# A change to a kernel

A Trainium2 kernel in Tile. Each change is traced through the code before it is run; then its result is given, and at the end why.

## The inputs

From the reference program:

~~~python
kernel_name = 'mk_conv_seq_d4_conv_nhwc256_015a15'
~~~

The reference program's inputs, by name, type and shape:

~~~text
x: float32 [4, 64, 256, 256]
L0_conv_z: float32 [1, 256, 33]
L0_conv_Xw1: float32 [33, 64]
L0_conv_Xb1: float32 [64]
L0_conv_Xw2: float32 [64, 64]
L0_conv_Xb2: float32 [64]
L0_conv_Xw3: float32 [64, 64]
L0_conv_Xb3: float32 [64]
L0_conv_Xwo: float32 [64, 64]
L0_conv_Xfreq: float32 [1, 64]
L0_conv_Yw1: float32 [33, 64]
L0_conv_Yb1: float32 [64]
L0_conv_Yw2: float32 [64, 64]
L0_conv_Yb2: float32 [64]
L0_conv_Yw3: float32 [64, 64]
L0_conv_Yb3: float32 [64]
L0_conv_Ywo: float32 [64, 64]
L0_conv_Yfreq: float32 [1, 64]
L0_conv_bias: float32 [64]
L1_conv_z: float32 [1, 256, 33]
L1_conv_Xw1: float32 [33, 64]
L1_conv_Xb1: float32 [64]
L1_conv_Xw2: float32 [64, 64]
L1_conv_Xb2: float32 [64]
L1_conv_Xw3: float32 [64, 64]
L1_conv_Xb3: float32 [64]
L1_conv_Xwo: float32 [64, 64]
L1_conv_Xfreq: float32 [1, 64]
L1_conv_Yw1: float32 [33, 64]
L1_conv_Yb1: float32 [64]
L1_conv_Yw2: float32 [64, 64]
L1_conv_Yb2: float32 [64]
L1_conv_Yw3: float32 [64, 64]
L1_conv_Yb3: float32 [64]
L1_conv_Ywo: float32 [64, 64]
L1_conv_Yfreq: float32 [1, 64]
L1_conv_bias: float32 [64]
L2_conv_v: float32 [2, 1, 1, 256, 256]
L2_conv_conv_w: float32 [2, 64, 64]
L2_conv_tau: float32 [2, 1, 1, 256, 256]
L3_conv_z: float32 [1, 256, 33]
L3_conv_Xw1: float32 [33, 64]
L3_conv_Xb1: float32 [64]
L3_conv_Xw2: float32 [64, 64]
L3_conv_Xb2: float32 [64]
L3_conv_Xw3: float32 [64, 64]
L3_conv_Xb3: float32 [64]
L3_conv_Xwo: float32 [64, 64]
L3_conv_Xfreq: float32 [1, 64]
L3_conv_Yw1: float32 [33, 64]
L3_conv_Yb1: float32 [64]
L3_conv_Yw2: float32 [64, 64]
L3_conv_Yb2: float32 [64]
L3_conv_Yw3: float32 [64, 64]
L3_conv_Yb3: float32 [64]
L3_conv_Ywo: float32 [64, 64]
L3_conv_Yfreq: float32 [1, 64]
L3_conv_bias: float32 [64]
~~~

## The kernel

This version passes the check below.

~~~python
import math
import numpy as np
import concourse.bass as bass
import concourse.tile as tile
from concourse import mybir
from concourse._compat import with_exitstack
F32 = mybir.dt.float32
F32R = mybir.dt.float32r
AF = mybir.ActivationFunctionType
ALU = mybir.AluOpType
PSUM = bass.MemoryType.PSUM
DRAM = bass.MemoryType.DRAM
B, C, S, EMB, ORD = 4, 64, 256, 33, 64
P = 128
ROW = S + P
GT = 4
BUFS = {"res": 1, "y": 3, "co": 2}
INV_2PI = float(np.float32(1.0 / (2.0 * math.pi)))
MAGIC = float(1.5 * 2.0**23)
C1 = 6.28125
C2 = 2028.0 / 2.0**20
C3 = float(np.float32(2.0 * math.pi - C1 - C2))
PI_IN = float(np.nextafter(np.float32(math.pi), np.float32(0)))
def ap(t, offset, dims):
    return bass.AP(tensor=t.tensor, offset=t.offset + offset, ap=dims)
@with_exitstack
def conv_seq_kernel(ctx, tc, x, fz, fw, bias, decay, haar, haar_row, factors, vt, taut, wmix, out):
    nc = tc.nc
    const = ctx.enter_context(tc.tile_pool(name="const", bufs=1))
    dram = ctx.enter_context(tc.tile_pool(name="dram", bufs=1, space=DRAM))
    zpool = ctx.enter_context(tc.tile_pool(name="zpool", bufs=1))
    tp = ctx.enter_context(tc.tile_pool(name="toep", bufs=5))
    io = ctx.enter_context(tc.tile_pool(name="io", bufs=2))
    mx = ctx.enter_context(tc.tile_pool(name="mx", bufs=2))
    psm = ctx.enter_context(tc.tile_pool(name="psm", bufs=4, space=PSUM))
    psx = ctx.enter_context(tc.tile_pool(name="psx", bufs=2, space=PSUM))
    hbt = const.tile([P, P], F32, name="hbt")
    hb = const.tile([P, P], F32R, name="hb")
    hbr = const.tile([P, P], F32R, name="hbr")
    hrow = const.tile([P, 2, P], F32, name="hrow")
    hsinv, ident = hrow[:, 0, :], hrow[:, 1, :]
    wb = const.tile([P, 2, P], F32, name="wb")
    bsb = const.tile([P, 3, C], F32, name="bsb")
    z = zpool.tile([P, 2, S, C], F32, name="z")
    sd = zpool.tile([P, 8, 2, 2, P], F32, name="sd")
    keep = [dram.tile([C, P, 2, 2, P], F32, name=f"keep{b}") for b in range(B)]
    coef = [dram.tile([2, C, P, S], F32, name=f"coef{b}") for b in range(B)]
    scales = dram.tile([S // 4 // GT, P, 2, GT, 16], F32, name="scales")
    pads = [dram.tile([C, 2, ROW], F32, name=f"pad{layer}") for layer in range(3)]
    late = dram.tile([B, C, P, 2, S], F32, name="late")
    room = z.rearrange("p h r c -> p (h r c)")
    free = [0]
    def part(n, parts=P):
        free[0] += n
        return room[:parts, free[0] - n : free[0]]
    dsb = part(S + 1)
    def filters(layer, queue):
        fz_sb, fw_sb = part(S + P, EMB), part(3 * P + 4)
        par = 3 * P
        st = {}
        def load():
            nc.sync.dma_start(fz_sb, fz[layer])
            queue.dma_start(fw_sb, fw[layer])
        def begin(n):
            ps = bank(f"fp{layer}_{n}").rearrange("p m s -> p (m s)")[:, :S]
            if n == 0:
                nc.tensor.matmul(ps, fz_sb[:, S:], fz_sb[:, :S], start=True, stop=True)
            else:
                nc.tensor.matmul(ps, fw_sb[:, (n - 1) * P : n * P], st["h"], start=True, stop=True)
            u, k = st["u"], st["k"] = part(S), part(S)
            nc.vector.tensor_scalar(
                u, ps, fw_sb[:, par + n : par + n + 1], fw_sb[:, par + 3 : par + 4], ALU.add, ALU.mult
            )
            nc.vector.tensor_scalar(k, u, INV_2PI, MAGIC, ALU.mult, ALU.add)
            nc.vector.tensor_scalar(k, k, -MAGIC, None, ALU.add)
        def finish(n):
            u, k, h = st["u"], st["k"], part(S)
            for c in (C1, C2, C3):
                nc.vector.scalar_tensor_tensor(u, k, -c, u, ALU.mult, ALU.add)
            nc.vector.tensor_scalar(u, u, PI_IN, -PI_IN, ALU.min, ALU.max)
            nc.scalar.activation(h, u, AF.Sin)
            st["h"] = h
        def end():
            ps = bank(f"fo{layer}").rearrange("p m s -> p (m s)")[:, :S]
            nc.tensor.matmul(ps, fw_sb[:, 2 * P : 3 * P], st["h"], start=True, stop=True)
            f = part(ROW)
            nc.vector.memset(f[:, S:], 0.0)
            nc.vector.scalar_tensor_tensor(f[:, :S], ps, dsb[:, S:], dsb[:, :S], ALU.mult, ALU.mult)
            for axis, queue in enumerate((nc.scalar, nc.sync)):
                queue.dma_start(pads[layer][:, axis, :], f[axis * C : (axis + 1) * C])
            st["f"] = f
        def warm(n):
            ps = psx.tile([P, 2, S], F32, name=f"warm{layer}", tag="mix")
            for i in range(n):
                nc.tensor.matmul(ps[:, i % 2, :], st["f"][:, :P], st["f"][:, :S], start=True, stop=True)
        steps = [(lambda n=n, do=do: do(n)) for n in range(3) for do in (begin, finish)]
        return [load, *steps, end, warm]
    def constants():
        signs = part(P)
        nc.sync.dma_start(hbt, haar[0])
        nc.sync.dma_start(signs, haar[1])
        nc.sync.dma_start(hrow, haar_row)
        nc.vector.memset(wb, 0.0)
        for r in range(2):
            nc.sync.dma_start(wb[r * C : (r + 1) * C, r, :], wmix)
        nc.scalar.copy(hb, signs)
        nc.scalar.copy(hbr, hbt)
    def tables():
        free[0] = S + 1
        vts, fac = (part(2 * 16 * S // 4).rearrange("p (i g k) -> p i g k", i=2, k=16) for _ in range(2))
        def load():
            nc.sync.dma_start(vts[:, 0], vt)
            nc.sync.dma_start(vts[:, 1], taut)
            nc.sync.dma_start(fac, factors)
        def scale(i):
            nc.vector.tensor_mul(vts[:, i], vts[:, i], fac[:, i])
            nc.sync.dma_start(
                scales[:, :, i].rearrange("n p g j -> p n (g j)"), vts[:, i].rearrange("p (n g) j -> p n (g j)", g=GT)
            )
        return [load, lambda: scale(0), lambda: scale(1)]
    def toeplitz(layer, c, name):
        t = tp.tile([P, 2, S], F32, name=name, tag="toep")
        nc.sync.dma_start(t, ap(pads[layer], c * 2 * ROW, [[1, P], [ROW, 2], [1, S]]))
        return t
    def bank(name):
        return psm.tile([P, 2, S], F32, name=name, tag="mm")
    def contract(ps, src, t):
        for m in range(2):
            nc.tensor.matmul(ps[:, m, :], src[:, 0, m * P : (m + 1) * P], t[:, ::-1], start=True, stop=False)
            nc.tensor.matmul(ps[:, m, P:], src[:, 1, m * P : (m + 1) * P], t[:, : P - 1 : -1], start=False, stop=True)
    def first(b, st, key, layer, new):
        def run(c):
            s = st[c]
            ps = bank(f"p{new}_{b}_{c}")
            contract(ps, s[key], s[layer][:, 0, :])
            a = io.tile([P, 2, S], F32, name=f"{new}_{b}_{c}", tag="mid")
            nc.scalar.copy(a, ps)
            s[new] = a
        return run
    def second(b, st, key, layer, res, new, tag, ahead=None):
        def run(c):
            s = st[c]
            if ahead is not None:
                s[ahead] = toeplitz(ahead, c, f"t{ahead}_{b}_{c}")
            ps = bank(f"p{new}_{b}_{c}")
            contract(ps, s[key], s[layer][:, 1, :])
            y = io.tile([P, 2, S], F32, name=f"{new}_{b}_{c}", tag=tag, bufs=BUFS[tag])
            nc.vector.scalar_tensor_tensor(y, s[res], bsb[:, layer, c : c + 1], ps, ALU.mult, ALU.add)
            s[new] = y
        return run
    def butterfly(b):
        d = mx.tile([P, 2, C], F32, name=f"bfly_{b}", tag="mag")
        nc.vector.tensor_sub(d, z[:, :, 0, :], z[:, :, 1, :])
        nc.vector.tensor_add(z[:, :, 0, :], z[:, :, 0, :], z[:, :, 1, :])
        nc.vector.tensor_copy(z[:, :, 1, :], d)
    events = []
    def at(tick, place, run, unit):
        events.append((tick, place, len(events), run, unit))
    def stream(stages, ticks):
        for unit, tick in enumerate(ticks):
            for s, stage in enumerate(stages):
                if stage is not None:
                    at(tick + s, -s, stage, unit)
    def convolutions(b, ticks, in_parts=(), border=None):
        st = {}
        def after(tick, n):
            return tick if border is None or tick < border or n < C // 4 - 2 else border + 3 * (tick - border)
        def load(c):
            xt = io.tile([P, 2, S], F32, name=f"x_{b}_{c}", tag="in", bufs=3)
            nc.sync.dma_start(xt, x[b, c].rearrange("(k p) w -> p k w", p=P))
            st[c] = {"x": xt, 0: toeplitz(0, c, f"t0_{b}_{c}")}
        last_second = second(b, st, "a1", 1, "y0", "y1", "res")
        def pairs(c):
            last_second(c)
            v = st.pop(c)["y1"].rearrange("p k (w e) -> p k w e", e=2)
            t = sd[:, c % 8]
            nc.vector.tensor_add(t[:, :, 0, :], v[:, :, :, 0], v[:, :, :, 1])
            nc.vector.tensor_sub(t[:, :, 1, :], v[:, :, :, 0], v[:, :, :, 1])
            nc.scalar.dma_start(keep[b][c], t)
        def levels(steps):
            def run(n):
                t = sd[:, n % 2 * 4 : n % 2 * 4 + 4]
                for step in steps:
                    v = t[:, :, :, 0, :].rearrange("p c k (w e) -> p (c k) w e", e=2 * step)
                    even, odd = v[:, :, :, 0], v[:, :, :, step]
                    nc.vector.tensor_sub(odd, even, odd)
                    nc.vector.scalar_tensor_tensor(even, even, 2.0, odd, ALU.mult, ALU.subtract)
            return run
        parts = {}
        def split(c):
            w = parts[c] = mx.tile([P, 2, 2, S], F32R, name=f"sp_{b}_{c}", tag="sp", bufs=1)
            t = sd[:, c % 8].rearrange("p k e w -> p k (e w)")
            nc.scalar.copy(w[:, 0], t)
            nc.vector.tensor_tensor(w[:, 1], t, w[:, 0].bitcast(F32), ALU.subtract)
        def down(c):
            ps = bank(f"pz_{b}_{c}")
            flat = "p k w -> p (k w)"
            if c in in_parts:
                for i in range(2):
                    nc.tensor.matmul(
                        ps.rearrange(flat), hbr, parts[c][:, i].rearrange(flat), start=(i == 0), stop=(i == 1)
                    )
            else:
                nc.tensor.matmul(
                    ps.rearrange(flat), hbt, sd[:, c % 8].rearrange("p k e w -> p (k e w)"), start=True, stop=True
                )
            t = io.tile([P, 2, S], F32, name=f"co_{b}_{c}", tag="co", bufs=BUFS["co"])
            nc.scalar.copy(t, ps)
            nc.sync.dma_start(coef[b][:, c].rearrange("k p w -> p k w"), t)
        stream(
            [load, first(b, st, "x", 0, "a0"), second(b, st, "a0", 0, "x", "y0", "y", ahead=1), first(b, st, "y0", 1, "a1"), pairs],
            ticks,
        )
        for n in range(C // 4):
            end = ticks[4 * n + 3] + 4
            for s, steps in enumerate([(1,), (2, 4), (8, 16, 32, 64)]):
                at(after(end + 1 + s, n), 1, levels(steps), n)
            for j in range(4):
                if 4 * n + j in in_parts:
                    at(after(end + 3 + j, n), 2, split, 4 * n + j)
                at(after(end + 4 + j, n), 2, down, 4 * n + j)
        return after(ticks[-1] + 11, C // 4 - 1)
    def mixing(b, start, n_act):
        st = {}
        def load(g):
            f = mx.tile([P, 2, S], F32, name=f"f_{b}_{g}", tag="f", bufs=3)
            nc.sync.dma_start(f, coef[b].rearrange("k c p w -> (k c) p w")[:, 2 * g : 2 * g + 2])
            st[g] = {"f": f}
            if g % GT == 0:
                t = mx.tile([P, 2, GT, 16], F32, name=f"vt_{b}_{g}", tag="vt")
                nc.sync.dma_start(t, scales[g // GT])
                st["vt", g // GT] = t
        def scale(g, i):
            return st["vt", g // GT][:, i, g % GT, :]
        def over(g, i, n):
            return scale(g, i)[:, :n].unsqueeze(2).to_broadcast([P, n, C])
        def mix(g):
            f = st[g]["f"]
            ps = psx.tile([P, 2, 2, S], F32, name=f"px_{b}_{g}", tag="mix")
            for q in range(2):
                for h in range(2):
                    nc.tensor.matmul(
                        ps[:, h, q, :],
                        f[:, q, h * P : (h + 1) * P],
                        wb.rearrange("p r n -> p (r n)"),
                        start=True,
                        stop=True,
                    )
            if g == 0:
                one, two = ps[:, :, 0, :P], ps[:, :, 0, P:]
                d = mx.tile([P, 2, P], F32, name=f"d_{b}", tag="mag")
                nc.vector.tensor_copy(d, two)
                nc.vector.tensor_sub(two, one, d)
                nc.vector.tensor_add(one, one, d)
            f4 = mx.tile([P, 16, C], F32, name=f"f4_{b}_{g}", tag="f4")
            px = ps.rearrange("p h q (r i o) -> p (h q r i) o", r=2, i=2)
            n = 16 - n_act
            nc.vector.tensor_tensor(f4[:, :n], px[:, :n], over(g, 0, n), ALU.mult)
            for j in range(n, 16):
                nc.scalar.mul(f4[:, j], px[:, j], scale(g, 0)[:, j : j + 1])
            st[g]["f4"] = f4
        def shrink(g):
            f4 = st[g]["f4"]
            mag = mx.tile([P, 16, C], F32, name=f"mag_{b}_{g}", tag="mag")
            nc.scalar.activation(mag, f4, AF.Abs)
            nc.scalar.activation(f4, f4, AF.Sign)
            nc.vector.tensor_sub(mag, mag, over(g, 1, 16))
            st[g]["mag"] = mag
        def signed(g):
            mag = st[g]["mag"]
            nc.vector.scalar_tensor_tensor(mag, mag, 0.0, st[g]["f4"], ALU.max, ALU.mult)
        def add(g):
            parts = st.pop(g)["mag"].rearrange("p (h r i) o -> p h r i o", h=2, i=2)
            nc.vector.tensor_add(z[:, :, 4 * g : 4 * g + 4, :], parts[:, :, :, 0, :], parts[:, :, :, 1, :])
        for g in range(S // 4):
            at(start + g - 2, 0, load, g)
            for s, stage in enumerate([mix, shrink, signed, add]):
                at(start + g + s, -1 - s, stage, g)
    def inverse(b, start, put_off):
        st = {}
        def fetch(c):
            if c == 0:
                butterfly(b)
            r = mx.tile([P, 2, 2, P], F32, name=f"r_{b}_{c}", tag="f", bufs=3)
            nc.sync.dma_start(r, keep[b][c])
            a = mx.tile([P, 2, 2, P], F32, name=f"zc_{b}_{c}", tag="mag")
            nc.scalar.copy(a, z[:, :, :, c].rearrange("p h (i k) -> p h k i", k=2))
            st[c] = {"r": r, "z": a}
        def rows(c):
            a = st[c]["z"]
            ps = psm.tile([P, 2, 2, P], F32, name=f"pw_{b}_{c}", tag="mm")
            for m in range(2):
                nc.tensor.matmul(ps[:, m, 0, :], a[:, 0, m, :], hsinv, start=True, stop=True)
                nc.tensor.transpose(ps[:, m, 1, :], a[:, 1, m, :], ident)
            w = mx.tile([P, 2, 2, 2, P], F32R, name=f"w_{b}_{c}", tag="f4")
            nc.scalar.copy(w[:, 0], ps)
            nc.vector.tensor_tensor(w[:, 1], ps, w[:, 0].bitcast(F32), ALU.subtract)
            st[c]["w"] = w
            if c not in put_off:
                st[c][2] = toeplitz(2, c, f"t2_{b}_{c}")
        def cols(c):
            ps = psm.tile([P, 2, 2, P], F32, name=f"pu_{b}_{c}", tag="mm")
            flat = "p m e w -> p (m e w)"
            for i in range(2):
                nc.tensor.matmul(
                    ps.rearrange(flat), hb, st[c]["w"][:, i].rearrange(flat), start=(i == 0), stop=(i == 1)
                )
            t = io.tile([P, 2, 2, P], F32, name=f"t_{b}_{c}", tag="res", bufs=BUFS["res"])
            nc.vector.scalar_tensor_tensor(t, st[c]["r"], 0.5, ps, ALU.mult, ALU.add)
            u = io.tile([P, 2, S], F32, name=f"u_{b}_{c}", tag="y", bufs=BUFS["y"])
            v = u.rearrange("p m (w e) -> p m w e", e=2)
            nc.vector.tensor_add(v[:, :, :, 0], t[:, :, 0, :], t[:, :, 1, :])
            nc.vector.tensor_sub(v[:, :, :, 1], t[:, :, 0, :], t[:, :, 1, :])
            st[c]["u"] = u
        ends = last(b, st, nc.scalar)
        for c in range(C):
            at(start + c, -1, fetch, c)
            at(start + c + 1, -9, rows, c)
            at(start + c + 2, -8, cols, c)
            if c in put_off:
                at(start + c + 3, -5, lambda c: nc.scalar.dma_start(late[b, c], st.pop(c)["u"]), c)
            else:
                for s, stage in enumerate(ends):
                    at(start + c + 3 + s, s - 7, stage, c)
    def last(b, st, queue):
        return [
            first(b, st, "u", 2, "a3"),
            second(b, st, "a3", 2, "u", "y3", "co"),
            lambda c: queue.dma_start(out[b, c].rearrange("(k p) w -> p k w", p=P), st.pop(c)["y3"]),
        ]
    def convolution(which, ticks):
        for (b, c), tick in zip(which, ticks):
            st = {}
            def load(c, b=b, st=st):
                u = io.tile([P, 2, S], F32, name=f"v_{b}_{c}", tag="in", bufs=3)
                nc.sync.dma_start(u, late[b, c])
                st[c] = {"u": u, 2: toeplitz(2, c, f"t2_{b}_{c}")}
            for s, stage in enumerate([load, *last(b, st, nc.sync)]):
                at(tick + s, -s, stage, c)
    def spread(begin, end, n=C):
        return [begin + i * (end - begin - 1) // (n - 1) for i in range(n)]
    put_off = [c for c in range(C) if c % 5 in (2, 4)]
    one, two, three = filters(0, nc.scalar), filters(1, nc.scalar), filters(2, nc.sync)
    one[0]()
    nc.sync.dma_start(dsb, decay)
    two[0]()
    nc.sync.dma_start(bsb, ap(bias, 0, [[0, P], [C, 3], [1, C]]))
    for do in (one[1], one[2], two[1], one[3], one[4], two[2], one[5], one[6], two[3], one[7], *two[4:7]):
        do()
    one[8](6)
    two[7]()
    two[8](9)
    for tick, do in enumerate([constants, None, None, *three[:-1], *tables()], 4):
        if do is not None:
            at(tick, 3, lambda unit, do=do: do(), 0)
    groups = S // 4
    ready = convolutions(0, range(C), in_parts=range(C))
    ahead = C
    start = ready + 3
    for b in range(B):
        mixing(b, start, 12 if b + 1 < B else 8)
        end = start + groups + 3
        if b + 1 < B:
            ready = convolutions(b + 1, spread(ahead, end + 2), in_parts=range(0, C, 2 if b == 0 else 1), border=end)
        else:
            convolution(
                [(i, c) for i in range(B - 1) for c in sorted(put_off)], spread(start - 2, end + 2, (B - 1) * len(put_off))
            )
        inverse(b, end, put_off if b + 1 < B else ())
        start = max(end + C, ready + 3)
        ahead = start - 3
    for _, _, _, stage, unit in sorted(events, key=lambda e: e[:3]):
        stage(unit)
def _haar_order():
    down = np.zeros((P, 2), np.int64)
    for q in range(2):
        down[0, q] = q
        n = 1
        while n < P:
            down[n : 2 * n, q] = 2 * n + q * n + np.arange(n)
            n *= 2
    local = np.zeros(P, np.int64)
    n = 1
    while n < P:
        length = P // n
        local[length // 2 :: length] = n + np.arange(n)
        n *= 2
    along = np.concatenate([local, P + np.arange(P)])
    return down.reshape(-1), along, local
def _haar_local():
    h = np.zeros((P, P))
    h[0] = 1.0 / 16.0
    n = 1
    while n < P:
        length = P // n
        for i in range(n):
            h[n + i, i * length : i * length + length // 2] = length**-0.5
            h[n + i, i * length + length // 2 : (i + 1) * length] = -(length**-0.5)
        n *= 2
    return h.astype(np.float32)
def _decay():
    t = np.linspace(0.0, 1.0, S)
    deltas = np.linspace(math.log(0.01) / 1.5, math.log(0.01) / 0.3, C)
    d = np.exp(-t[None, :] * np.abs(deltas)[:, None]).astype(np.float32)[:, ::-1]
    scale = np.repeat(np.array([1.0 / (2 * S), 1.0], np.float32), C)
    return np.concatenate([np.tile(d, (2, 1)), scale[:, None]], axis=1)
def kernel(**inputs):
    import concourse.bacc as _bacc
    from concourse.bass_utils import run_bass_kernel_spmd as _run
    g = {k: np.asarray(v) for k, v in inputs.items()}
    def lay(a):
        return np.ascontiguousarray(a)
    layers = ("L0", "L1", "L3")
    fz, fw = [], []
    for n in layers:
        fz.append(np.concatenate([g[f"{n}_conv_z"][0, ::-1].T, g[f"{n}_conv_Xw1"], g[f"{n}_conv_Yw1"]], axis=1))
        w = np.zeros((2, ORD, 3 * P + 4), np.float32)
        for i, a in enumerate("XY"):
            for k, name in enumerate(("w2", "w3", "wo")):
                w[i, :, k * P + i * ORD : k * P + (i + 1) * ORD] = g[f"{n}_conv_{a}{name}"]
            for k, name in enumerate(("b1", "b2", "b3", "freq")):
                w[i, :, 3 * P + k] = g[f"{n}_conv_{a}{name}"].reshape(ORD)
        fw.append(w.reshape(P, 3 * P + 4))
    down, along, level = _haar_order()
    def coefficients(a):
        a = a.reshape(2, S, S)[:, down][:, :, along]
        return lay(a.reshape(2, S // 4, 4, 2, P).transpose(4, 1, 3, 2, 0).reshape(P, S // 4, 16))
    local = _haar_local()
    half = (local * np.where(np.arange(P) == 0, math.sqrt(2.0), 1.0)[:, None]).astype(np.float32)
    scaled = (half * np.float32(math.sqrt(0.5)))[level]
    rows = np.repeat(np.abs(local).max(axis=1), 2).reshape(1, S // 4, 1, 4, 1)
    signs = np.sign(local)
    factors = np.stack(
        [
            (rows**power * np.stack([first, np.full(P, second)], axis=1).reshape(P, 1, 2, 1, 1) * np.ones((1, 2))).reshape(
                P, S // 4, 16
            )
            for power, first, second in ((2, np.abs(scaled).max(axis=1), 0.5), (1, np.ones(P), math.sqrt(0.5)))
        ],
        axis=1,
    ).astype(np.float32)
    arrays = {
        "x": lay(g["x"]),
        "fz": lay(np.stack(fz)),
        "fw": lay(np.stack(fw)),
        "bias": lay(np.stack([g[f"{n}_conv_bias"] for n in layers])),
        "decay": _decay(),
        "haar": lay(np.stack([signs.T, signs])),
        "haar_row": lay(np.stack([scaled, np.eye(P, dtype=np.float32)], axis=1)),
        "factors": lay(factors),
        "vt": coefficients(g["L2_conv_v"]),
        "taut": coefficients(g["L2_conv_tau"]),
        "wmix": lay(g["L2_conv_conv_w"].transpose(2, 0, 1).reshape(C, 2 * C)),
    }
    nc = _bacc.Bacc("TRN2", target_bir_lowering=False, num_devices=1)
    args = [
        nc.dram_tensor(f"in_{n}", a.shape, mybir.dt.from_np(a.dtype), kind="ExternalInput").ap()
        for n, a in arrays.items()
    ]
    args.append(nc.dram_tensor("out_y", (B, C, S, S), F32, kind="ExternalOutput").ap())
    with tile.TileContext(nc) as tc:
        conv_seq_kernel(tc, *args)
    r = _run(nc, [{f"in_{n}": a for n, a in arrays.items()}], core_ids=[0])
    return r.results[0]["out_y"]
~~~

## The check

Each version is built for the chip and then run in the instruction-level simulator with its race detector on. The run must end, and the outputs must be finite and agree with the reference within bounds. A version can fail by a data race, a semaphore race, a deadlock, NaN or inf, wrong values, a read of memory that it has not written, or a refusal by the build. The simulator fills memory that was never written with NaN and refuses most reads of bytes that still belong to an earlier tile. Tile gives a tile its slot at its first write; tiles of one tag take their slots in the order in which the code first writes them, while other ready work may be reordered; a deadlock over slots is found when the kernel is built.

## Change 1, to the kernel above

~~~diff
--- before.py
+++ after.py
@@ -14,6 +14,7 @@
 P = 128
 ROW = S + P
 GT = 4
+EARLY = 8
 BUFS = {"res": 1, "y": 3, "co": 2}
 INV_2PI = float(np.float32(1.0 / (2.0 * math.pi)))
 MAGIC = float(1.5 * 2.0**23)
@@ -34,7 +35,6 @@
     mx = ctx.enter_context(tc.tile_pool(name="mx", bufs=2))
     psm = ctx.enter_context(tc.tile_pool(name="psm", bufs=4, space=PSUM))
     psx = ctx.enter_context(tc.tile_pool(name="psx", bufs=2, space=PSUM))
-    hbt = const.tile([P, P], F32, name="hbt")
     hb = const.tile([P, P], F32R, name="hb")
     hbr = const.tile([P, P], F32R, name="hbr")
     hrow = const.tile([P, 2, P], F32, name="hrow")
@@ -96,7 +96,7 @@
         steps = [(lambda n=n, do=do: do(n)) for n in range(3) for do in (begin, finish)]
         return [load, *steps, end, warm]
     def constants():
-        signs = part(P)
+        signs, hbt = part(P), part(P)
         nc.sync.dma_start(hbt, haar[0])
         nc.sync.dma_start(signs, haar[1])
         nc.sync.dma_start(hrow, haar_row)
@@ -161,10 +161,14 @@
             for s, stage in enumerate(stages):
                 if stage is not None:
                     at(tick + s, -s, stage, unit)
-    def convolutions(b, ticks, in_parts=(), border=None):
+    def convolutions(b, ticks, borders=()):
         st = {}
         def after(tick, n):
-            return tick if border is None or tick < border or n < C // 4 - 2 else border + 3 * (tick - border)
+            for border in borders:
+                left = sum(t < border + 2 for t in ticks) // 4
+                if left - 2 <= n < left and tick >= border:
+                    return border + 3 * (tick - border)
+            return tick
         def load(c):
             xt = io.tile([P, 2, S], F32, name=f"x_{b}_{c}", tag="in", bufs=3)
             nc.sync.dma_start(xt, x[b, c].rearrange("(k p) w -> p k w", p=P))
@@ -195,15 +199,8 @@
         def down(c):
             ps = bank(f"pz_{b}_{c}")
             flat = "p k w -> p (k w)"
-            if c in in_parts:
-                for i in range(2):
-                    nc.tensor.matmul(
-                        ps.rearrange(flat), hbr, parts[c][:, i].rearrange(flat), start=(i == 0), stop=(i == 1)
-                    )
-            else:
-                nc.tensor.matmul(
-                    ps.rearrange(flat), hbt, sd[:, c % 8].rearrange("p k e w -> p (k e w)"), start=True, stop=True
-                )
+            for i in range(2):
+                nc.tensor.matmul(ps.rearrange(flat), hbr, parts[c][:, i].rearrange(flat), start=(i == 0), stop=(i == 1))
             t = io.tile([P, 2, S], F32, name=f"co_{b}_{c}", tag="co", bufs=BUFS["co"])
             nc.scalar.copy(t, ps)
             nc.sync.dma_start(coef[b][:, c].rearrange("k p w -> p k w"), t)
@@ -216,8 +213,7 @@
             for s, steps in enumerate([(1,), (2, 4), (8, 16, 32, 64)]):
                 at(after(end + 1 + s, n), 1, levels(steps), n)
             for j in range(4):
-                if 4 * n + j in in_parts:
-                    at(after(end + 3 + j, n), 2, split, 4 * n + j)
+                at(after(end + 3 + j, n), 2, split, 4 * n + j)
                 at(after(end + 4 + j, n), 2, down, 4 * n + j)
         return after(ticks[-1] + 11, C // 4 - 1)
     def mixing(b, start, n_act):
@@ -339,7 +335,8 @@
                 at(tick + s, -s, stage, c)
     def spread(begin, end, n=C):
         return [begin + i * (end - begin - 1) // (n - 1) for i in range(n)]
-    put_off = [c for c in range(C) if c % 5 in (2, 4)]
+    put_off = [[c for c in range(C) if c % 5 in (2, 4)]] * 2 + [range(2, C, 3), ()]
+    deferred = [(b, c) for b in range(B) for c in put_off[b]]
     one, two, three = filters(0, nc.scalar), filters(1, nc.scalar), filters(2, nc.sync)
     one[0]()
     nc.sync.dma_start(dsb, decay)
@@ -354,21 +351,32 @@
         if do is not None:
             at(tick, 3, lambda unit, do=do: do(), 0)
     groups = S // 4
-    ready = convolutions(0, range(C), in_parts=range(C))
-    ahead = C
-    start = ready + 3
+    ready = [convolutions(0, range(C))]
+    begin = C
+    start = ready[0] + 3
+    ends, ahead = [], []
     for b in range(B):
-        mixing(b, start, 12 if b + 1 < B else 8)
-        end = start + groups + 3
+        ends.append(start + groups + 3)
+        mixing(b, start, 12 if b + 1 < B else 7)
+        inverse(b, ends[b], put_off[b])
+        if b == 0:
+            ahead = spread(begin, ends[0] + 2)
+            ready.append(convolutions(1, ahead, borders=ends))
+        elif b == 1:
+            ahead = spread(begin, ends[1] + 2, C + EARLY)
+            ready.append(convolutions(2, ahead[:C], borders=ends))
+            ahead = ahead[C:]
+        elif b == 2:
+            more = spread(begin, ends[2] + 2, C - EARLY)
+            ready.append(convolutions(3, ahead + more, borders=ends[1:]))
+            free = sorted(set(range(begin, ends[2] + 2)) - set(more))
+            convolution(deferred[: len(free)], free)
+            deferred = deferred[len(free) :]
+        else:
+            convolution(deferred, spread(start - 2, ends[3] + 2, len(deferred)))
         if b + 1 < B:
-            ready = convolutions(b + 1, spread(ahead, end + 2), in_parts=range(0, C, 2 if b == 0 else 1), border=end)
-        else:
-            convolution(
-                [(i, c) for i in range(B - 1) for c in sorted(put_off)], spread(start - 2, end + 2, (B - 1) * len(put_off))
-            )
-        inverse(b, end, put_off if b + 1 < B else ())
-        start = max(end + C, ready + 3)
-        ahead = start - 3
+            start = max(ends[b] + C, ready[b + 1] + 3)
+            begin = start - 3
     for _, _, _, stage, unit in sorted(events, key=lambda e: e[:3]):
         stage(unit)
 def _haar_order():
~~~

### Trace

1. The diff in order:
- `EARLY = 8` is added.
- `hbt` leaves the `const` pool and becomes `part(P)`, a slice of `z` seen through `room`.
- `convolutions` takes `borders`. `after` delays the last two groups begun before each border.
- `down` always uses two F32R matmuls with `hbr`; `split` is always scheduled.
- `put_off` becomes a list per batch, and `deferred` lists (b, c) pairs.
- The batch loop is rewritten. Batch 3 starts eight channels early, deferred channels fill unused ticks, and the name `free` is assigned again.

2. Operands of `down`. `split` writes `parts[c]` (tag `sp`, bufs=1), and `down` reads it one step later. Can a later split come first in the code? `split(j+1)` and `down(j)` share a tick and place, and `down(j)` is registered first. Across groups, batch 2's `down(59)` and `split(60)` both fall at 275, with the down registered first. Batch 3's first split, at after(279) = 287, ties with batch 2's last down at 287, which was registered earlier. All splits write both halves, F32R against F32R `hbr`. This closes.

3. Ticks by hand.
- Batch 0: ticks 0..63, ready 74, start 77, `ends[0]` = 144.
- Batch 1: spread(64, 146), last tick 145. Tick 156 becomes 144+3*12 = 180. Start = max(208, 183) = 208 and begin = 205.
- `ends[1]` = 275. spread(205, 277, 72) gives 205..276: batch 2 gets 205..268, batch 3's first eight get 269..276.
- Batch 2's ready is after(279) = 287. Start = max(339, 290) = 339 and begin = 336.
- `ends[2]` = 406. `more` = 336 + i*71//55, that is 336, 337, 338, 339, 341, ... `free` holds the 16 unused ticks of 336..407, the first being 340.

4. The name `free`. The function already has `free = [0]`, and `part` does `free[0] += n` on it as a closure variable. The new `free = sorted(set(range(begin, ends[2] + 2)) - set(more))` stands in that same function, so it rebinds the variable that `part` reads. Does any `part` call run after it? `constants` and filter three's `begin`, `finish` and `end` are only registered by `at(...)`; they run in the final `sorted(events, ...)` loop. Before the change they allocated from 4353: `tables()` set 257 and then took two blocks of 2048. Now they allocate from 340.

5. What lay where when the list was built. `dsb` is 0..257. Filter one's `fz_sb`, `fw_sb` end at 641 and 1029; two's at 1413 and 1801; three's `fz_sb` is 1801..2185 and its `fw_sb` 2185..2573. Inside `fw_sb`, w2 is 2185..2313, w3 is 2313..2441, wo is 2441..2569 and the parameters are 2569..2573.

6. Deferred allocations from 340. `signs` is 340..468 and `hbt` 468..596; both are loaded and copied to `hb` and `hbr` within `constants`, so they come out right. Tile orders their writes after the older reads of those `z` bytes. Then for filter three:
- u0 596..852, k0 852..1108, h0 1108..1364.
- u1 1364..1620, k1 1620..1876, h1 1876..2132.
- u2 2132..2388, k2 2388..2644, h2 2644..2900, f 2900..3284.

7. Do these hit live data? k1 and h1 cover `fz_sb` columns, but only the `n == 0` matmul reads those, and it precedes them. u2 covers w2 and part of w3; `begin(2)` has by then issued its matmul with w3, so Tile's dependency makes the write follow that read. k2 covers all of wo and the parameters. The parameters were last read for u2, just before. But `end` then runs `nc.tensor.matmul(ps, fw_sb[:, 2 * P : 3 * P], st["h"], ...)`, which reads 2441..2569, now columns 53..181 of k2.

8. Consequence. k2 holds finite results of the `MAGIC` rounding, not the output weights. Layer 2's filter `f` is therefore built from wrong weights and goes to `pads[2]`. Every channel's last convolution reads `pads[2]` through `toeplitz(2, ...)`. All overlapping accesses are in the one tile `z`, so they are ordered and the bytes are written: neither a race nor a refused read follows. The values are finite and wrong in every batch.

9. Later tables. `vts` 257..2305 and `fac` 2305..4353 were sliced early and are loaded at tick 15, after `end` at tick 14. f's DMA reads precede that write in code order, so the scales come out intact.

10. The `sd` slots around the early start. Batch 3's `pairs` for c=5, 6, 7 run at ticks 278, 279, 280 with place -4 and write `sd[:, 5..7]`. For batch 2's n=15, end is 272, so the splits of channels 61, 62 and 63 are delayed to 278, 281 and 284 with place 2. Channel 61's slot is 61 % 8 = 5, and at 278 place -4 sorts before place 2. The three slots are overwritten before they are split. Batch 2's `coef` for channels 61 to 63 thus holds batch 3's data, before its levels: ordered by Tile, and again wrong values.

11. Slots and deadlock. `more` and `free` are disjoint, so one load is issued per tick. Tag `in` (3 slots) is written at place 0 after the second stage's place -2 read of the oldest tile. Deferred `y3` in `co` is written at t+2 and read at t+3, with at most one `down` tile in between. `toep` keeps its five slots; each deferred load adds one `t2` tile. No cycle appears.

12. Deferred DRAM. The first 16 pairs are from batch 0, whose `late` rows were written long before tick 340. The remaining 55 start at start-2, at least 468, and batch 2's rows come last in that list. Their writes precede in the code.

13. Weighing. The rebinding of `free` is certain on every schedule and corrupts the third filter for all outputs; the `sd` overwrite adds another wrong-value fault. Nothing found stops the build or the run beforehand. The forecast is a completed run with finite outputs far from the reference.

Verdict before the run: it gives wrong values (chance of passing: 3 in 100).

### Result

The version deadlocked.

~~~text
DeadlockException: Deadlock detected!
Tile vt_2_8_18074 (needed by I-18075, InstDMACopy from kernel.py::227) is waiting for a slot of tag 'vt' of pool 'mx' (bufs=2); all of that tag's slots are held by vt_2_0_17538, vt_2_4_17824.
Tile x_3_10_17590 (needed by I-17591, InstDMACopy from kernel.py::174) is waiting for a slot of tag 'in' of pool 'io' (bufs=3); all of that tag's slots are held by x_3_7_15445, x_3_8_17495, x_3_9_17540.
Tile u_1_1_15517 (needed by I-15518, InstTensorTensor from kernel.py::308) is waiting for a slot of tag 'y' of pool 'io' (bufs=3); all of that tag's slots are held by u_1_0_15464, y0_3_5_15432, y0_3_6_15491.
Tile r_1_5_15654 (needed by I-15655, InstDMACopy from kernel.py::281) is waiting for a slot of tag 'f' of pool 'mx' (bufs=3); all of that tag's slots are held by r_1_2_15493, r_1_3_15553, r_1_4_15615.
Tile y1_3_5_15532 (needed by I-15533, InstTensorScalarPtr from kernel.py::148) is waiting for a slot of tag 'res' of pool 'io' (bufs=1); all of that tag's slots are held by t_1_1_15515.
Tile t2_1_5_15666 (needed by I-15667, InstDMACopy from kernel.py::123) is waiting for a slot of tag 'toep' of pool 'toep' (bufs=5); all of that tag's slots are held by t1_3_6_15484, t1_3_7_15544, t2_1_0_15406, t2_1_1_15457, t2_1_3_15574.
Tile zc_1_6_15686 (needed by I-15687, InstTensorCopy from kernel.py::283) is waiting for a slot of tag 'mag' of pool 'mx' (bufs=2); all of that tag's slots are held by zc_1_4_15617, zc_1_5_15656.
If the tiles on a line above must be live at the same time, raise bufs= for their tag or give some of them another tag.
  line 469, in kernel: with tile.TileContext(nc) as tc:
~~~

## Trying a fix

Batch 3's channels 5 and 6 start at ticks 274 and 275, so `y0_3_5` and `y0_3_6` are live when inverse 1 writes `u_1_1` at 278, place -8. `u_1_0` holds the third `y` slot. Freeing `y0_3_5` needs `y1_3_5` (place -4); its `res` slot is held by `t_1_1`, which waits for `u_1_1`. `u_1_0` cannot go first: its second product's bank follows, in tag `mm`, one that needs `u_1_1`. The change's `spread(begin, ends[1] + 2, C + EARLY)` made consecutive ticks reach 276. The early channels must drain before the inverse: four ending at 272 do, and their `sd` slots are already split, which mends step 10. Step 4's `free` needs another name. More `y` slots would cure neither.

~~~diff
--- before.py
+++ after.py
@@ -15,5 +15,5 @@
 ROW = S + P
 GT = 4
-EARLY = 8
+EARLY = 4
 BUFS = {"res": 1, "y": 3, "co": 2}
 INV_2PI = float(np.float32(1.0 / (2.0 * math.pi)))
@@ -364,5 +364,5 @@
             ready.append(convolutions(1, ahead, borders=ends))
         elif b == 1:
-            ahead = spread(begin, ends[1] + 2, C + EARLY)
+            ahead = spread(begin, ends[1] - 2, C + EARLY)
             ready.append(convolutions(2, ahead[:C], borders=ends))
             ahead = ahead[C:]
@@ -370,7 +370,7 @@
             more = spread(begin, ends[2] + 2, C - EARLY)
             ready.append(convolutions(3, ahead + more, borders=ends[1:]))
-            free = sorted(set(range(begin, ends[2] + 2)) - set(more))
-            convolution(deferred[: len(free)], free)
-            deferred = deferred[len(free) :]
+            idle = sorted(set(range(begin, ends[2] + 2)) - set(more))
+            convolution(deferred[: len(idle)], idle)
+            deferred = deferred[len(idle) :]
         else:
             convolution(deferred, spread(start - 2, ends[3] + 2, len(deferred)))
~~~

The 68 ticks become 205..272. The last early `pairs` falls at 276, before `u_1_0` at 277. Slots 0..3 of `sd` are split at 271..274 and rewritten at 273..276, each after its split; slots 4..7 wait until 340. `part` again allocates from 4353. The risk is the border at 406: an added deferred load at tick 406 fills the five `toep` slots, though the next wait ends with a `pairs` that seems free to run. A pass is likely. Chance of passing: 83 in 100.

The patched version passed the check.

The run confirms that the version with all three hunks passes; no run tested one hunk alone, and it was not run on a chip. The patch cures the cycle by moving the overlap, and gives up four of the eight early channels and the overlap of the early channels' `y` tiles with those of inverse 1. "The early channels must drain before the inverse" is too strong: the passing kernel loads at 274 and 276, and its convolutions overlap that inverse. Nor do the four ending at 272 drain before all of it: `fetch(0)` stands at 275 and `rows(0)` at 276, place -9, ahead of the last early `pairs` at 276, place -4. The inverse's `res` and `y` tiles, from 277 on, come after them.

## Why change 1 failed

The rule comes from the check: a tile takes its slot at its first write, and tiles of one tag are first written in code order. A convolution holds a `y` tile while it waits for `res`, and `cols` holds the `res` tile while it waits for `y`. The order is safe only where a `y` slot comes free without a later `res` tile.

Before the change, spread(205, 277) over 64 channels ended at 273, 274 and 276. With no load at 275, no convolution wrote a `y` tile at 277, so the inverse's second tile at 278 found the third slot free.

The second and third faults have rules of their own. A closure reads the variable, not the list it once named, so rebinding `free` moves every deferred `part`. A ring slot such as `sd[:, c % 8]` may be rewritten only after its last reader in code order, because Tile orders the accesses as written.

On a chip. The build stops while the instructions are being ordered, so no program exists and nothing reaches a chip.

The trace in hindsight. Step 11 went wrong. It ends "No cycle appears" after looking at `in`, `co` and `toep`; it never ordered `y` (three slots) against `res` (one slot), although `cols` writes t in `res` and u in `y`, and `second` and `pairs` write the same two tags. Step 3 already had 269..276, and the places are in the code, so the order at tick 278 could be listed.

Steps 4 to 8 and step 10 recount correctly. Both faults are real in the code but were not run, because the build stops first. The patched version has neither: the list is named `idle`, and slots 0 to 3 are split at 271 to 274, each before batch 3 rewrites it at 273 to 276. Step 13 therefore ranked value faults above a build failure.

To carry over. When a change alters the spacing at which two pipelines overlap on shared tags, list the first writes of every shared tag in (tick, place) order across the overlap, and check at each first write that at least one slot of its tag comes free. The last reader of that slot's tile must need neither the waiting write, nor a slot held by its writer, nor a tile that must follow, in the order of some tag, one that waits for that write.
